# Renaming of the PSUM bank read-count bookkeeping (table, attribute and keyword) in the semaphore helper class and its callers

A Trainium2 kernel in raw Bass, reviewed for correctness before it was run.

## The reference

~~~python
import numpy as np
import jax
import jax.numpy as jnp
def _softmax(x, axis=-1):
    return jax.nn.softmax(x, axis=axis)
def _gelu(x):
    return jax.nn.gelu(x, approximate=True)
def _silu(x):
    return jax.nn.silu(x)
def _sigmoid(x):
    return jax.nn.sigmoid(x)
def _layernorm(x, axis=-1, eps=1e-05):
    m = jnp.mean(x, axis=axis, keepdims=True)
    v = jnp.var(x, axis=axis, keepdims=True)
    return (x - m) / jnp.sqrt(v + eps)
def _scatter_add(tgt, idx, src, axis=0):
    return tgt.at[idx].add(src)
def _segment_sum(src, seg, n):
    return jax.ops.segment_sum(src, seg, n)
kernel_name = 'mk_seq_preln_d1_jaxref_r4_0067f9'
def setup_inputs(seed: int=0):
    np.random.seed(seed)
    _w = jnp.asarray
    def _L0_attn_setup():
        import jax, jax.numpy as jnp
        import numpy as np
        D_MODEL = 256
        D_STATE = 16
        D_CONV = 4
        EXPAND = 2
        D_INNER = D_MODEL * EXPAND
        BATCH = 4
        SEQ_LEN = 1024
        def _silu(v):
            return v * jax.nn.sigmoid(v)
        key = jax.random.key(seed)
        ks = jax.random.split(key, 6)
        def rn(k, shape, scale):
            return jax.random.normal(k, shape, dtype=jnp.float32) * scale
        x = rn(ks[0], (BATCH, SEQ_LEN, D_MODEL), 1.0)
        in_proj_w = rn(ks[1], (2 * D_INNER, D_MODEL), D_MODEL ** (-0.5))
        conv_w = rn(ks[2], (D_INNER, 1, D_CONV), D_CONV ** (-0.5))
        conv_b = rn(ks[3], (D_INNER,), 0.02)
        x_proj_w = rn(ks[4], (2 * D_STATE + 1, D_INNER), D_INNER ** (-0.5))
        A_log = jnp.log(jnp.arange(1, D_STATE + 1, dtype=jnp.float32))
        D = jnp.ones((D_INNER,), jnp.float32)
        out_proj_w = rn(ks[5], (D_MODEL, D_INNER), D_INNER ** (-0.5))
        return dict(x=x, in_proj_w=in_proj_w, conv_w=conv_w, conv_b=conv_b, x_proj_w=x_proj_w, A_log=A_log, D=D, out_proj_w=out_proj_w)
    _L0_attn_in = _L0_attn_setup()
    def _L0_ffn_setup():
        import jax, jax.numpy as jnp
        import numpy as np
        D_MODEL = 256
        EXPANSION = 4
        D_HIDDEN = D_MODEL * EXPANSION
        NUM_STAGES = int(np.log2(D_HIDDEN))
        def butterfly(y, weights, dim):
            lead = y.shape[:-1]
            for stage in range(weights.shape[0]):
                s = 2 ** stage
                nb = dim // (2 * s)
                yr = y.reshape(*lead, nb, 2, s)
                a = yr[..., 0, :]
                b = yr[..., 1, :]
                w = weights[stage].reshape(nb, s, 2, 2)
                na = w[..., 0, 0] * a + w[..., 0, 1] * b
                nb2 = w[..., 1, 0] * a + w[..., 1, 1] * b
                y = jnp.stack([na, nb2], axis=-2).reshape(*lead, dim)
            return y
        key = jax.random.key(seed)
        ks = jax.random.split(key, 6)
        B, S = (4, 512)
        x = jax.random.normal(ks[0], (B, S, D_MODEL), jnp.float32)
        W_exp = jax.random.normal(ks[1], (D_MODEL, D_HIDDEN), jnp.float32) * 0.02
        b_exp = jnp.zeros((D_HIDDEN,), jnp.float32)
        up_weights = jax.random.normal(ks[2], (NUM_STAGES, D_HIDDEN // 2, 2, 2), jnp.float32) * 0.02
        up_bias = jnp.zeros((D_HIDDEN,), jnp.float32)
        down_weights = jax.random.normal(ks[3], (NUM_STAGES, D_HIDDEN // 2, 2, 2), jnp.float32) * 0.02
        W_con = jax.random.normal(ks[4], (D_HIDDEN, D_MODEL), jnp.float32) * 0.02
        b_con = jnp.zeros((D_MODEL,), jnp.float32)
        down_bias = jnp.zeros((D_MODEL,), jnp.float32)
        return dict(x=x, W_exp=W_exp, b_exp=b_exp, up_weights=up_weights, up_bias=up_bias, down_weights=down_weights, W_con=W_con, b_con=b_con, down_bias=down_bias)
    _L0_ffn_in = _L0_ffn_setup()
    _d = {'L0_attn_x': _L0_attn_in['x'], 'L0_attn_in_proj_w': _L0_attn_in['in_proj_w'], 'L0_attn_conv_w': _L0_attn_in['conv_w'], 'L0_attn_conv_b': _L0_attn_in['conv_b'], 'L0_attn_x_proj_w': _L0_attn_in['x_proj_w'], 'L0_attn_A_log': _L0_attn_in['A_log'], 'L0_attn_D': _L0_attn_in['D'], 'L0_attn_out_proj_w': _L0_attn_in['out_proj_w'], 'L0_ffn_W_exp': _L0_ffn_in['W_exp'], 'L0_ffn_b_exp': _L0_ffn_in['b_exp'], 'L0_ffn_up_weights': _L0_ffn_in['up_weights'], 'L0_ffn_up_bias': _L0_ffn_in['up_bias'], 'L0_ffn_down_weights': _L0_ffn_in['down_weights'], 'L0_ffn_W_con': _L0_ffn_in['W_con'], 'L0_ffn_b_con': _L0_ffn_in['b_con'], 'L0_ffn_down_bias': _L0_ffn_in['down_bias']}
    _x0 = _d['L0_attn_x']
    _d['L0_attn_x'] = jax.random.normal(jax.random.fold_in(jax.random.key(seed), 1), (2, 2048, 256), dtype=_x0.dtype)
    del _x0
    return _d
def reference(L0_attn_x, L0_attn_in_proj_w, L0_attn_conv_w, L0_attn_conv_b, L0_attn_x_proj_w, L0_attn_A_log, L0_attn_D, L0_attn_out_proj_w, L0_ffn_W_exp, L0_ffn_b_exp, L0_ffn_up_weights, L0_ffn_up_bias, L0_ffn_down_weights, L0_ffn_W_con, L0_ffn_b_con, L0_ffn_down_bias):
    def _L0_attn_ref(x, in_proj_w, conv_w, conv_b, x_proj_w, A_log, D, out_proj_w):
        import jax, jax.numpy as jnp
        import numpy as np
        D_MODEL = 256
        D_STATE = 16
        D_CONV = 4
        EXPAND = 2
        D_INNER = D_MODEL * EXPAND
        BATCH = 4
        SEQ_LEN = 1024
        def _silu(v):
            return v * jax.nn.sigmoid(v)
        b, l, _ = x.shape
        xz = jnp.einsum('bld,ed->ble', x, in_proj_w)
        x_inner, z = jnp.split(xz, 2, axis=-1)
        xc = jnp.transpose(x_inner, (0, 2, 1))
        xc = jax.lax.conv_general_dilated(xc, conv_w, window_strides=(1,), padding=[(D_CONV - 1, 0)], feature_group_count=D_INNER, dimension_numbers=('NCH', 'OIH', 'NCH'))
        xc = xc + conv_b[None, :, None]
        x_conv = _silu(jnp.transpose(xc, (0, 2, 1)))
        x_dbl = jnp.einsum('bld,ed->ble', x_conv, x_proj_w)
        delta = jax.nn.softplus(x_dbl[..., 0])
        B_ssm = x_dbl[..., 1:D_STATE + 1]
        C_ssm = x_dbl[..., D_STATE + 1:]
        A = -jnp.exp(A_log)
        def step(h, inp):
            x_t, d_t, B_t, C_t = inp
            dA = jnp.exp(d_t[:, None, None] * A)
            dB = d_t[:, None, None] * B_t[:, None, :]
            h = h * dA + x_t[:, :, None] * dB
            y_t = jnp.einsum('bdn,bn->bd', h, C_t)
            return (h, y_t)
        h0 = jnp.zeros((b, D_INNER, D_STATE), x.dtype)
        xs = (jnp.swapaxes(x_conv, 0, 1), jnp.swapaxes(delta, 0, 1), jnp.swapaxes(B_ssm, 0, 1), jnp.swapaxes(C_ssm, 0, 1))
        _, ys = jax.lax.scan(step, h0, xs)
        y = jnp.swapaxes(ys, 0, 1)
        y = y + x_conv * D
        y = y * _silu(z)
        return jnp.einsum('bld,od->blo', y, out_proj_w)
    def _L0_ffn_ref(x, W_exp, b_exp, up_weights, up_bias, down_weights, W_con, b_con, down_bias):
        import jax, jax.numpy as jnp
        import numpy as np
        D_MODEL = 256
        EXPANSION = 4
        D_HIDDEN = D_MODEL * EXPANSION
        NUM_STAGES = int(np.log2(D_HIDDEN))
        def butterfly(y, weights, dim):
            lead = y.shape[:-1]
            for stage in range(weights.shape[0]):
                s = 2 ** stage
                nb = dim // (2 * s)
                yr = y.reshape(*lead, nb, 2, s)
                a = yr[..., 0, :]
                b = yr[..., 1, :]
                w = weights[stage].reshape(nb, s, 2, 2)
                na = w[..., 0, 0] * a + w[..., 0, 1] * b
                nb2 = w[..., 1, 0] * a + w[..., 1, 1] * b
                y = jnp.stack([na, nb2], axis=-2).reshape(*lead, dim)
            return y
        h = jnp.einsum('bsd,dh->bsh', x, W_exp) + b_exp
        h = butterfly(h, up_weights, D_HIDDEN)
        h = jax.nn.gelu(h + up_bias, approximate=False)
        h = butterfly(h, down_weights, D_HIDDEN)
        y = jnp.einsum('bsh,hd->bsd', h, W_con) + b_con
        return y + down_bias
    x = L0_attn_x
    x = x + _L0_attn_ref(_layernorm(x, axis=-1), L0_attn_in_proj_w, L0_attn_conv_w, L0_attn_conv_b, L0_attn_x_proj_w, L0_attn_A_log, L0_attn_D, L0_attn_out_proj_w)
    x = x + _L0_ffn_ref(_layernorm(x, axis=-1), L0_ffn_W_exp, L0_ffn_b_exp, L0_ffn_up_weights, L0_ffn_up_bias, L0_ffn_down_weights, L0_ffn_W_con, L0_ffn_b_con, L0_ffn_down_bias)
    return x
_drawn_inputs = setup_inputs
def setup_inputs(seed=0):
    import zlib
    import numpy as np
    out = dict(_drawn_inputs(seed))
    spreads = {'L0_attn_D': (1.0, 0.2),
     'L0_ffn_b_exp': (0.0, 0.1),
     'L0_ffn_up_bias': (0.0, 0.1),
     'L0_ffn_b_con': (0.0, 0.1),
     'L0_ffn_down_bias': (0.0, 0.1)}
    factors = {'L0_attn_conv_b': 4.198}
    for name, (base, spread) in spreads.items():
        noise = np.random.default_rng([zlib.crc32(name.encode()), seed]).standard_normal(out[name].shape)
        drawn = base * np.exp(spread * noise) if base else spread * noise
        out[name] = jnp.asarray(drawn.astype(out[name].dtype))
    for name, factor in factors.items():
        out[name] = (out[name] * factor).astype(out[name].dtype)
    return out
~~~

## The kernel before

This version passed the check below.

Parts that the change does not touch are left out, as marked.

~~~python
from contextlib import ExitStack
import concourse.bass as bass
from concourse import mybir
F32 = mybir.dt.float32
F32R = mybir.dt.float32r
PARTS = ("high", "low")
PASSES = ((0, 0), (0, 1), (1, 0))
ALU = mybir.AluOpType
ACT = mybir.ActivationFunctionType
AXIS_X = mybir.AxisListType.X
P = 128
BATCH = 2
LENGTH = 2048
DM = 256
DI = 512
NS = 16
TAPS = 4
HID = 1024
TILE = 512
TILES = LENGTH // TILE
GR = TILE // P
MB = DM // P
CB = DI // P
HB = HID // P
BL = 16
NB = P // BL
HALO = TAPS - 1
XD = 1 + 2 * NS
SLOT = 32
LOW = 7
HIGH = 3
EPS = 1e-5
ATANH = [1 / 11, 1 / 9, 1 / 7, 1 / 5, 1 / 3]
WIDE_ORDER = (
    [("in", e, 0) for e in range(8)] + [("xp", 0, 0)] + [("in", e, 1) for e in range(8)] + [("xp", 0, 1)]
    + [("y", g, 0) for g in range(CB)] + [("out", 0, 0), ("out", 1, 0)]
    + [("up", j, 0) for j in range(4)] + [("y", g, 1) for g in range(CB)]
    + [("up", j, 0) for j in range(4, 6)] + [("out", 0, 1), ("out", 1, 1)]
    + [("up", 6, 0), ("up", 7, 0)] + [("up", j, 1) for j in range(HB)]
)
SMALL_ORDER = (
    [("ln1T", m, b) for b in range(BATCH) for m in range(MB)]
    + [("xtok", c, 0) for c in range(GR)] + [(name, 0, 0) for name in ("xdtok", "sums", "gap", "bd", "ct", "cbd", "u")]
    + [("cb", 0, 0), ("cb", 1, 0), ("moff", 0, 0)]
    + [("xtok", c, 1) for c in range(GR)] + [(name, 0, 1) for name in ("xdtok", "sums", "gap", "bd", "ct", "cbd", "u")]
    + [("ln2T", m, 0) for m in range(MB)] + [("cb", 0, 1), ("cb", 1, 1), ("moff", 0, 1)]
    + [("ln2T", m, 1) for m in range(MB)]
)
READERS = {"ln1T": 2, "ln2T": 2}
RING = 3
HRING = 2
FIRST_HALF_STEPS, VECTOR_STEPS = 50, 58
class Signal:
    def __init__(self, handle, count):
        self.handle, self.count, self.total = handle, count, BATCH * count
    def value(self, k, b, n, ago=0):
        return k * self.total + (b - ago) * self.count + n
class Banks:
    def __init__(self, nc, ctx, name, tiles, order):
        self.tiles, self.order = tiles, order
        self.written = [ctx.enter_context(nc.semaphore(f"{name}{i}_written")) for i in range(len(tiles))]
        self.read = [ctx.enter_context(nc.semaphore(f"{name}{i}_read")) for i in range(len(tiles))]
        self.place, self.products, self.reads = {}, [0] * len(tiles), [0] * len(tiles)
        for n, use in enumerate(order):
            bank = n % len(tiles)
            before = self.reads[bank]
            self.products[bank] += 1
            self.reads[bank] += READERS.get(use[0], 1)
            self.place[use] = (bank, self.products[bank], before, self.reads[bank])
    def bank(self, use):
        return self.place[use][0]
    def value(self, k, use, ago, of):
        name, i, b = use
        place = self.place[(name, i, (b - ago) % BATCH)]
        total = (self.products if of == "written" else self.reads)[place[0]]
        n = place[{"written": 1, "free": 2, "read": 3}[of]]
        return place[0], (k + (b - ago) // BATCH) * total + n
def bass_preln_ssm_butterfly_ffn(
    nc, x, in_proj_w, conv_w, conv_b, x_proj_w, A_log, D, out_proj_w,
    W_exp, b_exp, up_weights, up_bias, down_weights, W_con, b_con, down_bias, out,
):
    ctx = ExitStack()
    with ctx:
        def sb(name, shape, dt=F32):
            return ctx.enter_context(nc.sbuf_tensor(name, shape, dt))
        def sem(name):
            return ctx.enter_context(nc.semaphore(name))
        w_in = [sb(f"w_in_{part}", [P, MB, 2 * DI], F32R) for part in PARTS]
        w_x = sb("w_x", [P, CB, XD])
        w_out = sb("w_out", [P, CB, DM])
        w_up = [sb(f"w_up_{part}", [P, MB, HID], F32R) for part in PARTS]
        w_down = [sb(f"w_down_{part}", [P, HB, DM], F32R) for part in PARTS]
        bias_up = sb("bias_up", [P, HB])
        bias_out = sb("bias_out", [P, DM])
        taps = sb("taps", [P, CB, TAPS])
        tap_bias = sb("tap_bias", [P, CB])
        skip = sb("skip", [P, CB])
        rates = sb("rates", [P, NS])
        ident = sb("ident", [P, P])
        after = sb("after", [P, P])
        upto = sb("upto", [P, P])
        in_block = sb("in_block", [P, P])
        block_upto = sb("block_upto", [P, P])
        row_in_block = sb("row_in_block", [P, BL])
        later_in_block = sb("later_in_block", [P, BL])
        before_block = sb("before_block", [P, NB])
        restart = sb("restart", [P, GR, BL])
        ones = sb("ones", [P, P])
        minus_half = sb("minus_half", [P, GR])
        rate_before = sb("rate_before", [P, NB, NS])
        x_in = [sb(f"x_in{b}", [P, GR, DM]) for b in range(BATCH)]
        xn1 = [sb(f"xn1_{b}", [P, GR, DM]) for b in range(BATCH)]
        xnT = [sb(f"xnT_{part}", [P, MB, TILE], F32R) for part in PARTS]
# ... lines 114 to 132 left out
        sums_A = sb("sums_A", [P, 3 * GR, NS])
        decays = sb("decays", [P, 3, GR, NS])
        group_sum = sb("group_sum", [P, 1])
        group_decay = sb("group_decay", [P, 1])
        d_block = sb("d_block", [P, GR, BL])
        gaps = sb("gaps", [P, GR, BL])
        diag_sum = sb("diag_sum", [P, GR, BL])
        c_start = sb("c_start", [P, GR, P + SLOT])
        c_block = sb("c_block", [P, GR, NS])
        cbd_tok = sb("cbd_tok", [P, GR, NB, NS])
        b_end = sb("b_end", [P, GR, NS])
        b_hat = sb("b_hat", [P, TILE])
        c_hat = sb("c_hat", [P, TILE])
        c_startT = sb("c_startT", [P, TILE])
        m_mat = sb("m_mat", [P, TILE])
        yg = sb("yg", [P, CB, TILE])
        x1 = sb("x1", [P, GR, DM])
        x1b_xn2 = sb("x1b_xn2", [P, 2, GR, DM])
        x1b, xn2 = x1b_xn2[:, 0, :, :], x1b_xn2[:, 1, :, :]
        hid_f32 = sb("hid_f32", [P, HRING, TILE])
        hid = [sb(f"hid_{part}", [P, HRING, TILE], F32R) for part in PARTS]
        stats = sb("stats", [P, GR, 6])
        carrier = sb("carrier", [P, 1])
        mean_var = sb("mean_var", [P, GR, 2])
        var_eps = sb("var_eps", [P, 2 * BATCH, GR])
        rstd = sb("rstd", [P, 2 * BATCH, GR])
        wide = [ctx.enter_context(nc.psum_tensor(f"wide{i}", [P, TILE], F32)) for i in range(RING)]
        small = [ctx.enter_context(nc.psum_tensor(f"small{i}", [P, TILE], F32)) for i in range(RING)]
        acc = ctx.enter_context(nc.psum_tensor("acc", [P, GR, DM], F32))
        WIDE = Banks(nc, ctx, "wide", wide, WIDE_ORDER)
        SMALL = Banks(nc, ctx, "small", small, SMALL_ORDER)
        ACC = Banks(nc, ctx, "acc", [acc], [("down", 0, 0), ("down", 0, 1)])
        where = {name: banks for banks in (WIDE, SMALL, ACC) for name, _, _ in banks.order}
        def tile_of(name, i, b):
            return where[name].tiles[where[name].bank((name, i, b))]
        def written(eng, k, name, i, b, ago=0):
            bank, value = where[name].value(k, (name, i, b), ago, "written")
            eng.wait_ge(where[name].written[bank], value)
        def read(eng, k, name, i, b, ago=0, readers=None):
            bank, value = where[name].value(k, (name, i, b), ago, "read" if readers is None else "free")
            eng.wait_ge(where[name].read[bank], value + (readers or 0))
        def free(eng, k, name, i, b):
            bank, value = where[name].value(k, (name, i, b), 0, "free")
            eng.wait_ge(where[name].read[bank], value)
        def mark_written(ins, name, i, b):
            ins.then_inc(where[name].written[where[name].bank((name, i, b))], 1)
        def mark_read(ins, name, i, b):
            ins.then_inc(where[name].read[where[name].bank((name, i, b))], 1)
        x_loaded = [sem(f"x_loaded{b}") for b in range(BATCH)]
        out_stored = Signal(sem("out_stored"), 16)
        var1 = Signal(sem("var1"), 1)
        rstd1 = Signal(sem("rstd1"), 1)
        norm1 = Signal(sem("norm1"), 1)
        var2 = Signal(sem("var2"), 1)
        rstd2 = Signal(sem("rstd2"), 1)
        norm2 = Signal(sem("norm2"), 1)
        halo_moved = Signal(sem("halo_moved"), 1)
        halo_saved = Signal(sem("halo_saved"), 1)
        xi_copied = Signal(sem("xi_copied"), CB)
        convolved = Signal(sem("convolved"), CB)
        xc_ready = Signal(sem("xc_ready"), 1)
        z_ready = Signal(sem("z_ready"), 1)
        abs_ready = Signal(sem("abs_ready"), 1)
        exp_ready = Signal(sem("exp_ready"), 1)
        dB_ready = Signal(sem("dB_ready"), 1)
        delta_ready = Signal(sem("delta_ready"), 1)
        gap_w_ready = Signal(sem("gap_w_ready"), 1)
        c_placed = Signal(sem("c_placed"), 1)
        bd_ready = Signal(sem("bd_ready"), 1)
        sums_ready = Signal(sem("sums_ready"), 1)
        decays_ready = Signal(sem("decays_ready"), 1)
        group_decay_ready = Signal(sem("group_decay_ready"), 1)
        gaps_ready = Signal(sem("gaps_ready"), 1)
        diag_gaps = Signal(sem("diag_gaps"), 1)
        diag_exp = Signal(sem("diag_exp"), 1)
        diag_summed = Signal(sem("diag_summed"), 1)
        c_start_ready = Signal(sem("c_start_ready"), 1)
        cbd_ready = Signal(sem("cbd_ready"), 1)
        b_end_ready = Signal(sem("b_end_ready"), 1)
# ... lines 212 to 223 left out
        by_pool = [rstd1, rstd2, c_placed, bd_ready, diag_gaps, x1b_ready]
        def start(eng, signals):
            for s in signals:
                eng.sem_inc(s.handle, s.total)
        w_loaded = [sem(f"w_loaded{i}") for i in range(4)]
        s_loaded = sem("s_loaded")
# ... lines 230 to 258 left out
        SMALL_LOADS = 14
        low_at = [0]
        for s in range(LOW):
            low_at.append(low_at[-1] + HID // 2**s)
        products = (
            [("w_in", m, h) for m in range(MB) for h in range(2)] + [("w_x", 0, 0)]
            + [("w_out", h, 0) for h in range(2)] + [("wexpT", q, 0) for q in range(4)]
# ... lines 266 to 269 left out
        )
        number = {product: n for n, product in enumerate(products)}
        banks6 = wide + small
        def bank_for(product):
            return banks6[number[product] % len(banks6)]
        block = ctx.enter_context(nc.Block())
        @block.sync
# ... lines 277 to 400 left out
        def _(pe):
            def begin(product):
                n = number[product]
                if n >= len(banks6):
                    pe.wait_ge(taken, n - len(banks6) + 1)
                return bank_for(product)
            pe.wait_ge(masks_made, 1)
# ... lines 408 to 437 left out
            for i in range(2):
                for q in range(4):
# ... lines 440 to 442 left out
                    elif q == 2:
                        parts = [(1, low_at[1], low_at[2], 0)]
                    else:
                        parts = [(s, low_at[s], low_at[s + 1], low_at[s] - low_at[2]) for s in range(2, LOW)]
                    for s, lo, hi, at in parts:
# ... lines 448 to 471 left out
            for q in range(4):
# ... lines 473 to 476 left out
                last.then_inc(made, 1)
            for banks in (WIDE, SMALL, ACC):
                for handle, total in zip(banks.written, banks.products):
                    pe.sem_inc(handle, total)
            start(pe, [down_steps])
            pe.wait_ge(zeroed, 1)
            pe.wait_ge(masks_made, 3)
            pe.wait_ge(taken, len(products))
            def transposes(k, name, b, source, ready):
                for m in range(MB):
                    bank = tile_of(name, m, b)
                    free(pe, k, name, m, b)
                    if m == 0:
                        pe.wait_ge(ready.handle, ready.value(k, b, 1))
# ... lines 491 to 493 left out
            def in_projection(k, b, e):
                bank = tile_of("in", e, b)
                free(pe, k, "in", e, b)
                if e == 0:
                    for m in range(MB):
                        read(pe, k, "ln1T", m, b)
                for n, (m, w, x) in enumerate((m, w, x) for m in range(MB) for w, x in PASSES):
                    last = pe.matmul(bank[:, :], w_in[w][:, m, e * P:(e + 1) * P], xnT[x][:, m, :],
                                     start=n == 0, stop=n == MB * len(PASSES) - 1)
                mark_written(last, "in", e, b)
            def x_projection(k, b):
                bank = tile_of("xp", 0, b)
                free(pe, k, "xp", 0, b)
                pe.wait_ge(xc_ready.handle, xc_ready.value(k, b, 1))
                for g in range(CB):
                    last = pe.matmul(bank[0:XD, :], w_x[:, g, :], xc[b][:, g, :], start=g == 0, stop=g == CB - 1)
                mark_written(last, "xp", 0, b)
            def tokens_first(k, b):
                for c in range(GR):
                    bank = tile_of("xtok", c, b)
                    free(pe, k, "xtok", c, b)
                    for g in range(CB):
                        last = pe.transpose(bank[:, g * P:(g + 1) * P], xc[b][:, g, c * P:(c + 1) * P], ident[:, :])
                    mark_written(last, "xtok", c, b)
            def xd_tokens_first(k, b):
                bank = tile_of("xdtok", 0, b)
                free(pe, k, "xdtok", 0, b)
                read(pe, k, "xp", 0, b)
                for c in range(GR):
                    last = pe.transpose(bank[:, c * P:(c + 1) * P], xdT[:, c * P:(c + 1) * P], ident[:, :])
                mark_written(last, "xdtok", 0, b)
            def step_sums(k, b):
                bank = tile_of("sums", 0, b)
                free(pe, k, "sums", 0, b)
                pe.wait_ge(delta_ready.handle, delta_ready.value(k, b, 1))
                for n, mask in enumerate((upto, block_upto, after)):
# ... lines 530 to 533 left out
            def gap_products(k, b):
                bank = tile_of("gap", 0, b)
                free(pe, k, "gap", 0, b)
                pe.wait_ge(gap_w_ready.handle, gap_w_ready.value(k, b, 1))
                for c in range(GR):
# ... lines 539 to 541 left out
            def transpose_groups(k, name, b, source, ready):
                bank = tile_of(name, 0, b)
                free(pe, k, name, 0, b)
                pe.wait_ge(ready.handle, ready.value(k, b, 1))
                for c in range(GR):
                    last = pe.transpose(bank[:, c * P:(c + 1) * P], source(c), ident[:, :])
                mark_written(last, name, 0, b)
            def state_inputs(k, b):
                bank = tile_of("u", 0, b)
                free(pe, k, "u", 0, b)
                pe.wait_ge(b_end_ready.handle, b_end_ready.value(k, b, 1))
                for c in range(GR):
# ... lines 554 to 558 left out
            def spread_c(k, b):
                for h in range(2):
                    bank = tile_of("cb", h, b)
                    free(pe, k, "cb", h, b)
                    if h == 0:
                        pe.wait_ge(c_placed.handle, c_placed.value(k, b, 1))
# ... lines 565 to 567 left out
            def off_diagonal(k, b):
                bank = tile_of("moff", 0, b)
                free(pe, k, "moff", 0, b)
                read(pe, k, "bd", 0, b)
                read(pe, k, "cbd", 0, b)
# ... lines 573 to 576 left out
            def ssm_output(k, b, g):
                bank = tile_of("y", g, b)
                free(pe, k, "y", g, b)
                if g == 0:
                    read(pe, k, "moff", 0, b)
# ... lines 582 to 589 left out
            def out_projection(k, b, h):
                bank = tile_of("out", h, b)
                free(pe, k, "out", h, b)
                if h == 0:
                    pe.wait_ge(gated.handle, gated.value(k, b, CB))
# ... lines 595 to 600 left out
            def up(k, b, j):
                bank = tile_of("up", j, b)
                free(pe, k, "up", j, b)
                if j == 0:
                    for m in range(MB):
                        read(pe, k, "ln2T", m, b)
                for n, (m, w, x) in enumerate((m, w, x) for m in range(MB) for w, x in PASSES):
                    last = pe.matmul(bank[:, :], w_up[w][:, m, j * P:(j + 1) * P], xnT[x][:, m, :],
                                     start=n == 0, stop=n == MB * len(PASSES) - 1)
                mark_written(last, "up", j, b)
            def down(k, b, j):
                if j == 0:
                    free(pe, k, "down", 0, b)
                pe.wait_ge(hid_ready.handle, hid_ready.value(k, b, j + 1))
                for c in range(GR):
                    for n, (h, w) in enumerate(PASSES):
                        last = pe.matmul(acc[:, c, :], hid[h][:, j % HRING, c * P:(c + 1) * P], w_down[w][:, j, :],
                                         start=j == 0 and c % 2 == 0 and n == 0,
                                         stop=j == HB - 1 and n == len(PASSES) - 1, skip_group_check=True)
                if j == HB - 1:
                    mark_written(last, "down", 0, b)
                else:
                    last.then_inc(down_steps.handle, 1)
            def decayed_b(k, b):
# ... lines 625 to 635 left out
            def first_half(k):
                for e in range(8):
                    in_projection(k, 0, e)
                transposes(k, "ln1T", 1, xn1[1], norm1)
                x_projection(k, 0)
                tokens_first(k, 0)
# ... lines 642 to 665 left out
            def second_half(k, last=False):
                transposes(k, "ln2T", 0, xn2, norm2)
                spread_c(k, 1)
                ffn(k, 0, 0, 2)
# ... lines 670 to 676 left out
                ffn(k, 0, 6, HB)
                transposes(k, "ln2T", 1, xn2, norm2)
                down(k, 0, HB - 2)
                down(k, 0, HB - 1)
                ffn(k, 1, 0, HB)
                if not last:
                    transposes(k + 1, "ln1T", 0, xn1[0], norm1)
                down(k, 1, HB - 2)
                down(k, 1, HB - 1)
            transposes(1, "ln1T", 0, xn1[0], norm1)
            first_half(1)
            with pe.Fori(1, TILES) as k:
# ... lines 689 to 692 left out
        def _(act):
# ... lines 694 to 776 left out
            def gelu(k, b, j):
                if j >= HRING:
                    act.wait_ge(down_steps.handle, down_steps.value(k, b, j - HRING + 1))
                elif j == HRING - 1:
                    written(act, k, "down", 0, b, ago=1)
                else:
                    act.wait_ge(down_steps.handle, down_steps.value(k, b, HB - 1, ago=1))
                take(k, "up", j, b, hid_f32[:, j % HRING, :], tile_of("up", j, b)[:, :], func=ACT.Gelu,
# ... lines 785 to 787 left out
            def first_half(k):
# ... lines 789 to 796 left out
                copy_z(k, 0, 7)
                high_parts(k, "ln1T", 1, ("in", 7, 0))
                take_xd(k, 0)
                take_x_tok(k, 0, 0)
# ... lines 801 to 827 left out
            def second_half(k, last=False):
                high_parts(k, "ln2T", 0, ("in", 7, 1))
                exp_diagonal(k, 1)
                for j in range(HB):
                    gelu(k, 0, j)
                high_parts(k, "ln2T", 1, ("up", 7, 0))
                for j in range(HB):
                    gelu(k, 1, j)
                if not last:
                    high_parts(k + 1, "ln1T", 0, ("up", 7, 0, 1))
            high_parts(1, "ln1T", 0, ("up", 7, 0, 1))
            first_half(1)
            with act.Fori(1, TILES) as k:
                second_half(k)
                first_half(k + 1)
            second_half(TILES, last=True)
        @block.vector
        def _(dve):
            done = [0]
            def link(ins):
                done[0] += 1
                ins.then_inc(vector_setup, 1)
                dve.wait_ge(vector_setup, done[0])
            def norm_stats(k, b, slot, source, var, link):
                for c in range(GR):
                    ins = dve.bn_stats(stats[:, c, :], source[:, c, :])
                link(ins)
                dve.memset(carrier[:, :], 0.0)
                for c in range(GR):
                    ins = dve.bn_aggr(mean_var[:, c, :], stats[:, c, :])
                link(ins)
                dve.tensor_scalar(var_eps[:, slot, :], mean_var[:, :, 1], EPS, None, ALU.add).then_inc(var.handle, 1)
            def normalise(k, b, slot, source, target, ready, normed):
                dve.wait_ge(ready.handle, ready.value(k, b, 1))
                for c in range(GR):
                    ins = dve.tensor_scalar(target[:, c, :], source[:, c, :], mean_var[:, c, 0:1],
                                            rstd[:, slot, c:c + 1], ALU.subtract, ALU.mult)
                ins.then_inc(normed.handle, 1)
            start(dve, by_vector)
            for banks in (WIDE, SMALL, ACC):
                for handle, total in zip(banks.read, banks.reads):
                    dve.sem_inc(handle, total)
            dve.wait_ge(masks_made, 1)
            for s in range(LOW):
                rows = 2**(s + 1)
                dve.tensor_copy(perm[0:rows, s, :].rearrange("q (r w) -> q r w", w=rows),
                                ident[0:rows, 0:rows].unsqueeze(1).to_broadcast([rows, P // rows, rows]))\
                    .then_inc(perm_made, 1)
            for b in range(BATCH):
                dve.wait_ge(x_loaded[b], 16)
                norm_stats(1, b, b, x_in[b], var1, link)
                normalise(1, b, b, x_in[b], xn1[b], rstd1, norm1)
                dve.wait_ge(norm1.handle, norm1.value(1, b, 1))
            dve.wait_ge(masks_made, 3)
            dve.wait_ge(rates_exp, 1)
            dve.tensor_reduce(row_in_block[:, :], ident[:, :].rearrange("p (j u) -> p u j", u=BL), AXIS_X, ALU.add)
            dve.tensor_tensor(m_mat[:, 0:P], block_upto[:, :], ident[:, :], ALU.subtract)
            link(dve.tensor_scalar(rates[:, :], rates[:, :], -1.0, None, ALU.mult))
            dve.tensor_reduce(later_in_block[:, :], m_mat[:, 0:P].rearrange("p (j u) -> p u j", u=BL), AXIS_X, ALU.add)
            dve.tensor_tensor(rate_before[:, :, :], before_block[:, :].unsqueeze(2).to_broadcast([P, NB, NS]),
                              rates[:, :].unsqueeze(1).to_broadcast([P, NB, NS]), ALU.mult)
            dve.tensor_tensor(bias_out[:, :], bias_raw[:, 0, :], bias_raw[:, 1, :], ALU.add)
            def receive(product, target, source, op=None, other=None):
                dve.wait_ge(made, number[product] + 1)
                if op is None:
                    ins = dve.tensor_copy(target, source)
                else:
                    ins = dve.tensor_tensor(target, other, source, op)
                ins.then_inc(taken, 1)
                dve.wait_ge(taken, number[product] + 1)
            high_count = [0]
            def low_part(product, low, high):
                high_count[0] += 1
                dve.wait_ge(highs, high_count[0])
                dve.tensor_tensor(low, bank_for(product)[:, :], high.bitcast(F32), ALU.subtract).then_inc(taken, 1)
                dve.wait_ge(taken, number[product] + 1)
            for m in range(MB):
                for h in range(2):
                    low_part(("w_in", m, h), *(w_in[part][:, m, h * 512:(h + 1) * 512] for part in (1, 0)))
# ... lines 907 to 912 left out
            for i in range(2):
# ... lines 914 to 916 left out
                for s in range(1, LOW):
                    wide_as = path.rearrange("p (m w) -> p m w", w=2**s)
                    cols = HID // 2**s
                    bank = bank_for(("low", i, 2 if s == 1 else 3))
                    at = 0 if s == 1 else low_at[s] - low_at[2]
                    weights = bank[:, at:at + cols].unsqueeze(2).to_broadcast([P, cols, 2**s])
                    if s == 1:
                        receive(("low", i, 2), wide_as, weights, ALU.mult, wide_as)
                    elif s < LOW - 1:
                        if s == 2:
                            dve.wait_ge(made, number[("low", i, 3)] + 1)
                        link(dve.tensor_tensor(wide_as, wide_as, weights, ALU.mult))
                    else:
                        receive(("low", i, 3), wide_as, weights, ALU.mult, wide_as)
                if i == 0:
# ... lines 932 to 936 left out
            def mix(weights, stage, source, target, transposed):
                span = 2**stage
                weight = lambda q, o, i: weights[:, stage, q, (2 * i + o if transposed else 2 * o + i):][:, 0:1]
                pairs = [(g // span % 2, g) for g in range(HB)]
                for o, g in pairs:
                    low = g - o * span
                    q = (low // (2 * span)) * span + low % span
                    ins = dve.tensor_scalar(target[:, g, :], source[:, low, :], weight(q, o, 0), None, ALU.mult)
                link(ins)
                for o, g in pairs:
# ... lines 947 to 949 left out
                                                   target[:, g, :], ALU.mult, ALU.add)
                link(ins)
            dve.wait_ge(made, number[("up_low", HB - 1, 0)] + 1)
            mix(high_w[0], 0, mixed, wexpT, False)
            mix(high_w[0], 1, wexpT, mixed, False)
            mix(high_w[0], 2, mixed, wexpT, False)
            dve.tensor_tensor(bias_up[:, :], wexpT[:, :, DM], up_bias_sb[:, :], ALU.add).then_inc(prepared, 1)
            dve.wait_ge(w_loaded[3], 16)
            mix(high_w[1], 2, raw_con, con_mixed, True)
            mix(high_w[1], 1, con_mixed, raw_con, True)
            mix(high_w[1], 0, raw_con, con_mixed, True)
            dve.sem_inc(prepared, 1)
            for m in range(MB):
                for h in range(2):
                    low_part(("w_up", m, h), *(w_up[part][:, m, h * 512:(h + 1) * 512] for part in (1, 0)))
            for q in range(4):
                low_part(("w_down", q, 0), *(w_down[part][:, 2 * q:2 * q + 2, :].rearrange(flat) for part in (1, 0)))
            dve.sem_inc(prepared, 1)
            dve.memset(xdT[:, :], 0.0)
            dve.memset(dA[:, :, :], 0.0)
            dve.memset(c_start[:, :, :], 0.0)
            for b in range(BATCH):
                dve.memset(state[b][:, :], 0.0)
                dve.memset(state_end[b][:, :], 0.0)
                ins = dve.memset(halo[b][:, :, :], 0.0)
            ins.then_inc(zeroed, 1)
            dve.wait_ge(zeroed, 1)
            start(dve, [vector_steps])
            def convolve(k, b, e):
                read(dve, k, "in", e, b)
                for tap in range(TAPS - 2, -1, -1):
                    ins = dve.scalar_tensor_tensor(xc[b][:, e, :], xi[:, e, tap:tap + TILE], taps[:, e, tap:tap + 1],
                                                   xc[b][:, e, :], ALU.mult, ALU.add)
                    if tap:
                        link(ins)
                ins.then_inc(convolved.handle, 1)
            def low_parts(k, name, b):
                for m in range(MB):
                    read(dve, k, name, m, b, readers=1)
                    mark_read(dve.tensor_tensor(xnT[1][:, m, :], tile_of(name, m, b)[:, :],
                                                xnT[0][:, m, :].bitcast(F32), ALU.subtract), name, m, b)
            def low_hidden(k, b, *blocks):
                for j in blocks:
                    dve.wait_ge(hid_high.handle, hid_high.value(k, b, j + 1))
                    dve.tensor_tensor(hid[1][:, j % HRING, :], hid_f32[:, j % HRING, :],
                                      hid[0][:, j % HRING, :].bitcast(F32), ALU.subtract).then_inc(hid_ready.handle, 1)
            def take_x_tok(k, b, c):
                written(dve, k, "y", CB - 1, b, ago=1)
                written(dve, k, "xtok", c, b)
                mark_read(dve.tensor_copy(x_tok[:, c, :], tile_of("xtok", c, b)[:, :]), "xtok", c, b)
            def take_xd(k, b):
                dve.wait_ge(c_placed.handle, c_placed.value(k, b, 1, ago=1))
                written(dve, k, "xdtok", 0, b)
                mark_read(dve.tensor_copy(xd[:, :, :], tile_of("xdtok", 0, b)[:, :]
                                          .rearrange("p (c w) -> p c w", w=P)[:, :, 0:XD]), "xdtok", 0, b)
                read(dve, k, "xdtok", 0, b)
                dve.scalar_tensor_tensor(soft[:, 0, :], xd[:, :, 0], -1.0, xd[:, :, 0], ALU.mult, ALU.max)\
                    .then_inc(abs_ready.handle, 1)
            def softplus(k, b):
                den, inv, q, sq, p, log_half, relu = (soft[:, n, :] for n in range(2, 9))
                dve.wait_ge(exp_ready.handle, exp_ready.value(k, b, 1))
                link(dve.tensor_scalar(den, soft[:, 1, :], 2.0, None, ALU.add))
                link(dve.reciprocal(inv, den))
                link(dve.tensor_tensor(q, soft[:, 1, :], inv, ALU.mult))
                link(dve.tensor_tensor(sq, q, q, ALU.mult))
                link(dve.tensor_scalar(p, sq, 1 / 13, None, ALU.mult))
                for c in ATANH:
                    link(dve.scalar_tensor_tensor(p, p, c, sq, ALU.add, ALU.mult))
                dve.tensor_scalar(relu, xd[:, :, 0], 0.0, None, ALU.max)
                link(dve.scalar_tensor_tensor(log_half, p, 1.0, q, ALU.add, ALU.mult))
                written(dve, k, "sums", 0, b, ago=1)
                link(dve.scalar_tensor_tensor(delta[:, :], log_half, 2.0, relu, ALU.mult, ALU.add))
                dve.wait_ge(bd_ready.handle, bd_ready.value(k, b, 1, ago=1))
                dve.tensor_tensor(dB[:, :, :], xd[:, :, 1:1 + NS], delta[:, :].unsqueeze(2).to_broadcast([P, GR, NS]),
                                  ALU.mult).then_inc(dB_ready.handle, 1)
                dve.tensor_tensor(dA[:, :, 0:NS], rates[:, :].unsqueeze(1).to_broadcast([P, GR, NS]),
                                  delta[:, :].unsqueeze(2).to_broadcast([P, GR, NS]), ALU.mult)
# ... lines 1027 to 1068 left out
            def advance_state(k, b):
# ... lines 1070 to 1074 left out
                for c in range(GR):
                    at = SLOT * c
                    before = state_end[b][:, :] if c == 0 else state[b][at:at + NS, :]
                    to = state_end[b][:, :] if c == GR - 1 else state[b][at + SLOT:at + SLOT + NS, :]
                    ins = dve.scalar_tensor_tensor(to, before, group_decay[at:at + NS, :], bank[at:at + NS, :],
                                                   ALU.mult, ALU.add)
                    if c == GR - 1:
                        mark_read(ins, "u", 0, b)
                    elif c == GR - 2:
                        ins.then_inc(states_ready.handle, 1)
                        dve.wait_ge(states_ready.handle, states_ready.value(k, b, 1))
                    else:
                        link(ins)
            def weigh_diagonal(k, b):
# ... lines 1089 to 1124 left out
            def second_norm(k, b):
                norm_stats(k, b, BATCH + b, x1, var2, link)
                written(dve, k, "ln2T", MB - 1, b, ago=1)
                normalise(k, b, BATCH + b, x1, xn2, rstd2, norm2)
            def first_norm(k, b, loaded):
# ... lines 1130 to 1132 left out
                norm_stats(k + 1, b, b, x_in[b], var1, link)
                written(dve, k, "ln1T", MB - 1, b)
                normalise(k + 1, b, b, x_in[b], xn1[b], rstd1, norm1)
            def final(k, b):
                dve.wait_ge(x1b_ready.handle, x1b_ready.value(k, b, 1))
                written(dve, k, "down", 0, b)
                mark_read(dve.tensor_tensor(x1b, acc[:, :, :], x1b, ALU.add), "down", 0, b)
            at = [None, 0]
            def link(ins):
                at[1] += 1
                ins.then_inc(vector_steps.handle, 1)
                dve.wait_ge(vector_steps.handle, vector_steps.value(at[0], 0, at[1]))
            def first_half(k):
                at[:] = [k, 0]
                for e in range(CB):
                    convolve(k, 0, e)
                low_parts(k, "ln1T", 1)
                take_x_tok(k, 0, 2)
                take_x_tok(k, 0, 3)
# ... lines 1152 to 1175 left out
            def second_half(k, last=False):
                at[:] = [k, FIRST_HALF_STEPS]
                low_parts(k, "ln2T", 0)
                weigh_diagonal(k, 1)
                low_hidden(k, 0, 0, 1)
# ... lines 1181 to 1188 left out
                low_hidden(k, 0, 7)
                low_parts(k, "ln2T", 1)
                final(k, 0)
                low_hidden(k, 1, 0, 1, 2)
# ... lines 1193 to 1198 left out
                if not last:
                    low_parts(k + 1, "ln1T", 0)
                final(k, 1)
                assert last or at[1] == VECTOR_STEPS, at[1]
            low_parts(1, "ln1T", 0)
            first_half(1)
            with dve.Fori(1, TILES) as k:
# ... lines 1206 to 1208 left out
_INS = ["L0_attn_x", "L0_attn_in_proj_w", "L0_attn_conv_w", "L0_attn_conv_b", "L0_attn_x_proj_w", "L0_attn_A_log",
        "L0_attn_D", "L0_attn_out_proj_w", "L0_ffn_W_exp", "L0_ffn_b_exp", "L0_ffn_up_weights", "L0_ffn_up_bias",
        "L0_ffn_down_weights", "L0_ffn_W_con", "L0_ffn_b_con", "L0_ffn_down_bias"]
_OUT = ((BATCH, LENGTH, DM), "float32")
def kernel(**inputs):
# ... lines 1214 to 1219 left out
    for name in _INS:
        a = _np.ascontiguousarray(inputs[name])
        arrays[f"in_{name}_dram"] = a
        args.append(nc.dram_tensor(f"in_{name}_dram", a.shape, _mybir.dt.from_np(a.dtype), kind="ExternalInput").ap())
    shape, dtype = _OUT
    args.append(nc.dram_tensor("out_dram", shape, _mybir.dt.from_np(_np.dtype(dtype)), kind="ExternalOutput").ap())
# ... lines 1226 to 1229 left out
~~~

## The change

The change gives one name, "takes", to the number of times a product is taken out of its PSUM bank. The table `READERS` becomes `TAKES`, the per-bank counter `self.reads` becomes `self.takes`, and the keyword `readers=` of `read` becomes `takes=`. The semaphores `read`, the helper names and all counts are meant to stay as they were, so the instruction stream should be the same as before.

~~~diff
--- before.py
+++ after.py
@@ -45,9 +45,9 @@
     + [("xtok", c, 1) for c in range(GR)] + [(name, 0, 1) for name in ("xdtok", "sums", "gap", "bd", "ct", "cbd", "u")]
     + [("ln2T", m, 0) for m in range(MB)] + [("cb", 0, 1), ("cb", 1, 1), ("moff", 0, 1)]
     + [("ln2T", m, 1) for m in range(MB)]
 )
-READERS = {"ln1T": 2, "ln2T": 2}
+TAKES = {"ln1T": 2, "ln2T": 2}
 RING = 3
 HRING = 2
 FIRST_HALF_STEPS, VECTOR_STEPS = 50, 58
 class Signal:
@@ -59,21 +59,21 @@
     def __init__(self, nc, ctx, name, tiles, order):
         self.tiles, self.order = tiles, order
         self.written = [ctx.enter_context(nc.semaphore(f"{name}{i}_written")) for i in range(len(tiles))]
         self.read = [ctx.enter_context(nc.semaphore(f"{name}{i}_read")) for i in range(len(tiles))]
-        self.place, self.products, self.reads = {}, [0] * len(tiles), [0] * len(tiles)
+        self.place, self.products, self.takes = {}, [0] * len(tiles), [0] * len(tiles)
         for n, use in enumerate(order):
             bank = n % len(tiles)
-            before = self.reads[bank]
+            before = self.takes[bank]
             self.products[bank] += 1
-            self.reads[bank] += READERS.get(use[0], 1)
-            self.place[use] = (bank, self.products[bank], before, self.reads[bank])
+            self.takes[bank] += TAKES.get(use[0], 1)
+            self.place[use] = (bank, self.products[bank], before, self.takes[bank])
     def bank(self, use):
         return self.place[use][0]
     def value(self, k, use, ago, of):
         name, i, b = use
         place = self.place[(name, i, (b - ago) % BATCH)]
-        total = (self.products if of == "written" else self.reads)[place[0]]
+        total = (self.products if of == "written" else self.takes)[place[0]]
         n = place[{"written": 1, "free": 2, "read": 3}[of]]
         return place[0], (k + (b - ago) // BATCH) * total + n
 def bass_preln_ssm_butterfly_ffn(
     nc, x, in_proj_w, conv_w, conv_b, x_proj_w, A_log, D, out_proj_w,
@@ -167,11 +167,11 @@
             return where[name].tiles[where[name].bank((name, i, b))]
         def written(eng, k, name, i, b, ago=0):
             bank, value = where[name].value(k, (name, i, b), ago, "written")
             eng.wait_ge(where[name].written[bank], value)
-        def read(eng, k, name, i, b, ago=0, readers=None):
-            bank, value = where[name].value(k, (name, i, b), ago, "read" if readers is None else "free")
-            eng.wait_ge(where[name].read[bank], value + (readers or 0))
+        def read(eng, k, name, i, b, ago=0, takes=None):
+            bank, value = where[name].value(k, (name, i, b), ago, "read" if takes is None else "free")
+            eng.wait_ge(where[name].read[bank], value + (takes or 0))
         def free(eng, k, name, i, b):
             bank, value = where[name].value(k, (name, i, b), 0, "free")
             eng.wait_ge(where[name].read[bank], value)
         def mark_written(ins, name, i, b):
@@ -864,9 +864,9 @@
                                             rstd[:, slot, c:c + 1], ALU.subtract, ALU.mult)
                 ins.then_inc(normed.handle, 1)
             start(dve, by_vector)
             for banks in (WIDE, SMALL, ACC):
-                for handle, total in zip(banks.read, banks.reads):
+                for handle, total in zip(banks.read, banks.takes):
                     dve.sem_inc(handle, total)
             dve.wait_ge(masks_made, 1)
             for s in range(LOW):
                 rows = 2**(s + 1)
@@ -984,9 +984,9 @@
                         link(ins)
                 ins.then_inc(convolved.handle, 1)
             def low_parts(k, name, b):
                 for m in range(MB):
-                    read(dve, k, name, m, b, readers=1)
+                    read(dve, k, name, m, b, takes=1)
                     mark_read(dve.tensor_tensor(xnT[1][:, m, :], tile_of(name, m, b)[:, :],
                                                 xnT[0][:, m, :].bitcast(F32), ALU.subtract), name, m, b)
             def low_hidden(k, b, *blocks):
                 for j in blocks:
~~~

## The check

The check is the build for the chip, then a run in the instruction-level simulator with its race detector on. The run must end, and the outputs must be finite and agree with the reference within bounds. The ways it can end:

A. it passes
B. a data race: two accesses to the same memory (SBUF, PSUM or DRAM) that nothing orders, a PSUM bank conflict among them
C. a semaphore race: a wait that different increments can meet, or an increment or clear that is not ordered with a wait and can change what the wait sees
D. deadlock or hang: instructions wait on each other for ever, whether the build finds the cycle, the simulator stops, or the run times out
E. NaN or inf turns up in an output or on the way
F. wrong values: finite, but they differ from the reference by more than the check allows
G. a read of memory that was never written or still holds another tile's data, or an access out of bounds
H. the build refuses the kernel: no space, an operand or instruction that the hardware rules do not allow, or a check of the builder such as low-precision accumulation
I. the chip stops the program with an error

## The review, before the run

The diff changes names in the `Banks` class, in the helper `read`, in the seeding loop of the Vector engine and in `low_parts`. No shape, operand, instruction or order is edited. The two risks are a count that shifts and an old name that survives.

**Counts in `Banks`.**
- `before = self.takes[bank]` is read before `self.takes[bank] += TAKES.get(use[0], 1)`. The place tuple is still (bank, products, before, after), and the index map `{"written": 1, "free": 2, "read": 3}` is untouched.
- `SMALL_ORDER` has 36 uses over 3 banks, so 12 products per bank and trip.
- The four `ln1T` uses stand at positions 0, 1, 2, 3 (banks 0, 1, 2, 0). The four `ln2T` uses stand at 29, 30, 34, 35 (banks 2, 0, 1, 2).
- With two takes each, the totals are 15, 14 and 15, or 44 in all. `TAKES` holds the same two keys and values as `READERS`.
- `WIDE_ORDER` has 46 uses, one take each: 16, 15 and 15. `ACC` has 2.

**Seeding against waits.**
- `value` multiplies `k` by `self.takes[bank]`, and the Vector engine seeds with `zip(banks.read, banks.takes)`. Both read the same list, so for `k` = 1 the base equals the seed.
- Example: `ln1T`, m = 0, b = 0 on small bank 0. The seed is 15 and `free` waits for 15.
- ScalarE's take of the high part brings the semaphore to 16, and `read(dve, k, name, m, b, takes=1)` waits for 15 + 0 + 1 = 16. The Vector engine's `mark_read` makes it 17.
- The next use of that bank, `ln1T` m = 1, b = 1, has before = 2, so its `free` waits for 17. Every later trip adds 15 to both sides.

**The keyword in `read`.**
- `"read" if takes is None else "free"` and `value + (takes or 0)` both use the new parameter. Calls without it, such as `read(pe, k, "ln1T", m, b)`, still take the "read" branch.
- The parameter keeps its position after `ago`, so positional calls keep their meaning.
- The only visible call with the keyword is in `low_parts`, and it is renamed.

**Name collisions.** `TAKES` differs from `TAPS`. The attribute `takes` and the parameter `takes` are separate from ScalarE's function `take` and the setup semaphore `taken`. Inside `read` the parameter shadows nothing that the body needs.

**Memory ordering.** The PSUM handoff is unchanged. TensorE waits in `free`, ScalarE takes the high part, the Vector engine waits for that one take before its subtract, and TensorE reuses the bank after two takes. ScalarE and VectorE are therefore still not in one of these banks together. `xnT`, `hid`, `state` and `acc` are ordered by waits whose values do not change.

**Slots, uninitialised reads, numerics.** No tile is added, no memset moves and no arithmetic differs. The earlier version passed with the same values.

**Least trusted place.** The omitted lines could still hold `READERS`, `.reads` or `readers=`, which would raise a Python error while the kernel is being built. The likely candidates are the ScalarE helpers (694 to 776) and the signal tables (212 to 223).

The need for the old names there is small. `self.reads` served only `place`, `value` and the one seeding loop, all shown. The keyword serves only a second taker that must follow the first. That taker is the Vector engine's `low_parts`, because ScalarE's `high_parts` goes first and has only the product itself and earlier readers of `xnT` to wait for. The seeding of `written` on TensorE uses `banks.products`, which keeps its name.

Chances: A 0.95, B 0.005, C 0.005, D 0.01, E 0.003, F 0.007, G 0.003, H 0.015, I 0.002.

Forecast: A

## The result

The version passed the check.

## Why

The version passed, and the printed diff explains it. Only names change; every number that reaches a semaphore is computed as before.

**Take counts per bank.** `TAKES = {"ln1T": 2, "ln2T": 2}` has the keys and values of `READERS`. `SMALL_ORDER` has 36 uses, so 12 per bank. The two-take uses stand at positions 0, 1, 2, 3, 29, 30, 34 and 35, on banks 0, 1, 2, 0, 2, 0, 1 and 2. The totals are therefore 15, 14 and 15.
- Had the `ln2T` key been lost, the totals would be 14, 13 and 13 against 15, 14 and 15 real increments. A `free` wait behind an `ln2T` product would be met after one take at the latest, while VectorE might still be reading the bank. Not run.

**Seed and wait base.** `value` takes its base from `(self.products if of == "written" else self.takes)`. The seeding loop takes the same list from `zip(banks.read, banks.takes)`. In trip `k` = 1, small bank 0 is seeded with 15, and `free` for `ln1T`, m = 0, b = 0 waits for 15.
- Had `value` used `self.products` for both, the base would be 12. The wait in `low_parts` would ask for 13, which the seed of 15 already meets. That wait is the only one ahead of the subtract in `low_parts`, so VectorE would not be held for the product or for the high part in `xnT[0]`. Not run.

**The two takes of one product.** `read(dve, k, name, m, b, takes=1)` uses the "free" value plus one, which is 16 in this case. ScalarE's take brings the semaphore to 16, and VectorE's `mark_read` brings it to 17. The next use of the bank, `ln1T` m = 1, b = 1, has `before` = 2, so its `free` waits for 17. The order TensorE, ScalarE, VectorE, TensorE on that bank still holds.
- Had the call lost its keyword, the helper would take the "read" value, 17. `low_parts` would then wait for its own later increment and never get past it. Not run.

**Order of the two lines in `__init__`.** `before = self.takes[bank]` still precedes the `+=`. With the two exchanged, `free` for that first `ln1T` use would ask for 17 before TensorE had written the product whose takes lead to 17. Not run.

**Surviving old names.** A leftover `READERS`, `.reads` or `readers=` on a line that Python executes would raise an error while the kernel is being constructed. The version was built and ran to its end, so none stands on an executed line.

**Not settled.** The two instruction streams were not compared, so their identity is inferred from the diff. The pass on the unchanged parts adds nothing to what the earlier version's pass already showed about them.

## On a chip

No chip run is shown. The Trainium skill's page "PSUM — Partial Sum Buffer" says that two engines on one bank and quadrant at once raise an error instead of being held apart, so the handoffs rest on the same semaphore waits there; the code leaves those waits unchanged, but their real timing was not run.

## The review in hindsight

The forecast was right. The deciding step was to work the counts through with numbers: totals of 15, 14 and 15, a seed of 15, a `low_parts` wait for 16 and the next `free` at 17. It then observed that "Both read the same list, so for `k` = 1 the base equals the seed", which settles the link that matters most.

The least trusted place was also well chosen. A surviving old name was the one failure that the printed lines could not exclude, and the pass now excludes it for every executed line. The argument that no other engine needed the keyword was an inference about ScalarE's left-out helpers, though it was worded as fact; the result agrees with it.

One small gap is that the review did not connect that residual risk to a letter. A Python error during construction would have ended the build, so H is the nearest letter.

## What to carry to other kernels

When a rename touches semaphore bookkeeping, check that the seed, the per-trip base and the per-use offset still come from one list, and work one bank through two consecutive uses with real numbers. Check each default and keyword that selects a branch: here `takes=1` and no keyword lead to different wait values. A leftover old name that nothing defines any more shows itself as soon as a line that reads it is executed, whereas a base taken from a similar list can leave waits that are met too early.
